# A change to a kernel

A Trainium2 kernel in raw Bass. Each change is traced through the code before it is run; then its result is given, and at the end why.

## The inputs

From the reference program:

~~~python
kernel_name = 'mk_metaformer_d1_conv_nchw128_r4_4e395d'
_drawn_inputs = setup_inputs
def setup_inputs(seed: int=0):
    np.random.seed(seed)
    _w = jnp.asarray
    def _rec_inputs():
        import jax
        import jax.numpy as jnp
        _gk = jax.random.key(seed)
        x = -7.109e-05 + 0.9999 * jax.random.normal(jax.random.fold_in(_gk, 1), (8, 32, 64, 64), jnp.float32)
        return x
    x = _rec_inputs()
    def _L0_conv_setup():
        import jax, jax.numpy as jnp
        import numpy as np
        HEADS = 4
        WS = 8
        EPS = 1e-06
        key = jax.random.key(seed)
        k1, k2, k3 = jax.random.split(key, 3)
        B, C, H, W = (8, 32, 64, 64)
        x = jax.random.normal(k1, (B, C, H, W), dtype=jnp.float32)
        norm_w = jnp.ones((C,), dtype=jnp.float32)
        norm_b = jnp.zeros((C,), dtype=jnp.float32)
        qkv_w = jax.random.normal(k2, (3 * C, C), dtype=jnp.float32) * C ** (-0.5)
        qkv_b = jnp.zeros((3 * C,), dtype=jnp.float32)
        proj_w = jax.random.normal(k3, (C, C), dtype=jnp.float32) * C ** (-0.5)
        proj_b = jnp.zeros((C,), dtype=jnp.float32)
        return {'x': x, 'norm_w': norm_w, 'norm_b': norm_b, 'qkv_w': qkv_w, 'qkv_b': qkv_b, 'proj_w': proj_w, 'proj_b': proj_b}
    _L0_conv_all = _L0_conv_setup()
    _L0_conv_in = {k: v for k, v in _L0_conv_all.items() if k in ('norm_w', 'norm_b', 'qkv_w', 'qkv_b', 'proj_w', 'proj_b')}
    del _L0_conv_all
    def _L0_ffn_setup():
        import jax, jax.numpy as jnp
        import numpy as np
        B, N, D, C, E, K = (8, 2048, 32, 32, 8, 2)
        key = jax.random.key(seed)
        k0, k1, k2 = jax.random.split(key, 3)
        x = jax.random.normal(k0, (B, N, D), dtype=jnp.float32)
        router_w = jax.random.normal(k1, (D, E), dtype=jnp.float32) * 0.05
        router_b = jnp.zeros((E,), dtype=jnp.float32)
        expert_w = jax.random.normal(k2, (E, D, C), dtype=jnp.float32) * (1.0 / np.sqrt(D))
        expert_b = jnp.zeros((E, C), dtype=jnp.float32)
        return {'x': x, 'router_w': router_w, 'router_b': router_b, 'expert_w': expert_w, 'expert_b': expert_b}
    _L0_ffn_all = _L0_ffn_setup()
    _L0_ffn_in = {k: v for k, v in _L0_ffn_all.items() if k in ('router_w', 'router_b', 'expert_w', 'expert_b')}
    del _L0_ffn_all
    return {'x': x, 'L0_conv_norm_w': _L0_conv_in['norm_w'], 'L0_conv_norm_b': _L0_conv_in['norm_b'], 'L0_conv_qkv_w': _L0_conv_in['qkv_w'], 'L0_conv_qkv_b': _L0_conv_in['qkv_b'], 'L0_conv_proj_w': _L0_conv_in['proj_w'], 'L0_conv_proj_b': _L0_conv_in['proj_b'], 'L0_ffn_router_w': _L0_ffn_in['router_w'], 'L0_ffn_router_b': _L0_ffn_in['router_b'], 'L0_ffn_expert_w': _L0_ffn_in['expert_w'], 'L0_ffn_expert_b': _L0_ffn_in['expert_b']}
def setup_inputs(seed=0):
    import zlib
    import numpy as np
    out = dict(_drawn_inputs(seed))
    spreads = {'L0_conv_norm_w': (1.0, 0.2),
     'L0_conv_norm_b': (0.0, 0.1),
     'L0_conv_qkv_b': (0.0, 0.1),
     'L0_conv_proj_b': (0.0, 0.1),
     'L0_ffn_router_b': (0.0, 0.1),
     'L0_ffn_expert_b': (0.0, 0.1)}
    factors = {}
    for name, (base, spread) in spreads.items():
        noise = np.random.default_rng([zlib.crc32(name.encode()), seed]).standard_normal(out[name].shape)
        drawn = base * np.exp(spread * noise) if base else spread * noise
        out[name] = jnp.asarray(drawn.astype(out[name].dtype))
    for name, factor in factors.items():
        out[name] = (out[name] * factor).astype(out[name].dtype)
    return out
~~~

## The kernel

This version passes the check below. Parts that the changes do not touch are left out, as marked.

~~~python
from contextlib import ExitStack
import concourse.bass as bass
from concourse import mybir
B, C, H, W = 8, 32, 64, 64
HEADS, WS, E = 4, 8, 8
D = C // HEADS
TOK = WS * WS
NW = W // WS
P = 128
IMG = P // C
GROUPS = B // IMG
CHUNK = WS * W
BANDS = H // WS
CHUNKS = GROUPS * BANDS
QUAD = 4
QUADS = CHUNKS // QUAD
PAIRS = IMG // 2
HALVES = HEADS // 2
SPLITS = 3
SCALE = float(D) ** -0.5
EPS_CONV, EPS_FFN, EPS_INST = 1e-6, 1e-5, 1e-6
WEIGHTS = (("c_centre", (P,)), ("c_mean", (C,)), ("c_spread", (QUAD, P)), ("c_eps", (3,)),
# ... lines 23 to 26 left out
FAR = -3.0e38
F32 = mybir.dt.float32
BF16 = mybir.dt.bfloat16
ALU = mybir.AluOpType
ACT = mybir.ActivationFunctionType
AX = mybir.AxisListType
def metaformer_block(nc, io):
    x_v = io["x"].rearrange("(g b) c y x -> g (b c) (y x)", b=IMG)
    out_v = io["out"].rearrange("(g b) c (n y) x -> (b c) g n (y x)", b=IMG, y=WS)
    with ExitStack() as ctx:
        def sb(name, shape, dt=F32):
            return ctx.enter_context(nc.sbuf_tensor(name, shape, dt))
        def sem(name):
            return ctx.enter_context(nc.semaphore(name))
# ... lines 41 to 47 left out
        t_norm = x_win
# ... lines 49 to 53 left out
        v_flat = v_cols[:].rearrange("p u g b n d -> p (u g b n d)")
# ... lines 55 to 65 left out
        k_sb = sb("k_sb", [P, CHUNK])
        neg_max = sb("neg_max", [P, 4, PAIRS * HEADS])
        gate_f32 = sb("gate_f32", [P, QUADS * CHUNK])
        g_work = sb("g_work", [P, 2, CHUNK])
        g_diff, g_exp = g_work[:, 0, :], g_work[:, 1, :]
        probs = late[:, :].rearrange("p (s n) -> p s n", s=4)
        o_tok = sb("o_tok", [P, 2, 16, 32])
        o_rden = sb("o_rden", [P, 2, 32])
        o_norm = sb("o_norm", [P, 2, 8, 32])
        o_chan = sb("o_chan", [P, CHUNK])
        gate_parts = sb("gate_parts", [P, SPLITS, CHUNK], BF16)
        gate_rows = sb("gate_rows", [P, QUADS * QUAD * CHUNK], BF16)
        def g3(k):
            return v_flat[:, k * CHUNK:(k + 1) * CHUNK].rearrange("p (g e) -> p g e", e=E)
        logit, logit_t, g_a, g_b, g_mask1, g_mask2, g_rest, gate_t = (
            v_flat[:, k * CHUNK:(k + 1) * CHUNK] for k in range(8))
        small = sb("small", [P, 6, CHUNK // E])
        weights = sb("weights_sb", [P, io["weights"].shape[1]])
        const, at = {}, 0
        for n, dims in WEIGHTS:
# ... lines 86 to 96 left out
        bank = [ctx.enter_context(nc.psum_tensor(f"bank{i}", [P, 512], F32)) for i in range(8)]
# ... lines 98 to 103 left out
        def norm_sems(tag):
            return {n: sem(f"{tag}_{n}") for n in
                    ("centred_ps", "squared", "var_ps", "std_ready", "rstd_ready", "rstd_ps", "normed")}
        ln1, ln2 = norm_sems("ln1"), norm_sems("ln2")
# ... lines 108 to 133 left out
        x2_done = sem("x2_done")
        logits_ps = sem("logits_ps")
        gate_step = sem("gate_step")
        gate_diff = sem("gate_diff")
        gate_part = sem("gate_part")
        gate_exp = sem("gate_exp")
        gates_in = sem("gates_in")
        x_rep_in = [sem(f"x_rep_in{u}") for u in range(2)]
# ... lines 142 to 144 left out
        summed = sem("summed")
        stored = sem("stored")
        out_free = sem("out_free")
        XC, NORMED, X2, SH, EXP, OT, SC, Y, SUM, OUT, ONE = 2, 2, 3, 2, 2, 2, 2, 2, 2, 2, 1
        GATE_OPS = 20
        block = ctx.enter_context(nc.Block())
        @block.sync
        def _(sp):
            per = BANDS // QUAD
            for q in range(QUADS):
                sp.dma_start(stage[:, q * QUAD * CHUNK:(q + 1) * QUAD * CHUNK],
                             x_v[q // per, :, (q % per) * QUAD * CHUNK:(q % per + 1) * QUAD * CHUNK]
                             ).then_inc(x_loaded[q], 16)
            def move_gates(ats):
                for j, at in enumerate(ats):
                    for s in range(SPLITS):
                        sp.dma_start(gate_rows[32 * s:32 * s + 32, bass.ds(at, CHUNK)],
                                     gate_parts[32 * j:32 * j + 32, s, :]).then_inc(gates_in, 16)
            def repeat_tokens(at, pair):
                for b in range(IMG):
                    for e in range(IMG):
                        sp.dma_start(x_rep[32 * e:32 * e + 32, pair, b, :, :].rearrange("p j n -> p (j n)"),
                                     t_norm[32 * b:32 * b + 32, bass.ds(at, 2 * CHUNK)]).then_inc(x_rep_in[pair], 16)
            sp.wait_ge(ln2["normed"], QUAD + NORMED)
            first = [j * CHUNK for j in range(QUAD)]
            repeat_tokens(first[0], 0)
            sp.wait_ge(gate_step, GATE_OPS + ONE)
            move_gates(first)
            repeat_tokens(first[2], 1)
            with sp.Fori(0, QUADS - 1) as q:
                used0 = sp.snap(q * QUAD + (2 + SUM))
                split, used1 = sp.snap(q * GATE_OPS + (2 * GATE_OPS + ONE)), sp.snap(q * QUAD + (4 + SUM))
                ats = [sp.snap(q * (QUAD * CHUNK) + (QUAD + j) * CHUNK) for j in range(QUAD)]
                sp.wait_ge(summed, used0)
                repeat_tokens(ats[0], 0)
                sp.wait_ge(gate_step, split)
                move_gates(ats)
                sp.wait_ge(summed, used1)
                repeat_tokens(ats[2], 1)
        @block.gpsimd
        def _(pool):
            pool.sem_inc(out_free, OUT)
            pool.memset(v_flat, 0.0).then_inc(filled, 1)
            pool.memset(gate_rows[:, :], 0.0).then_inc(filled, 1)
            pool.wait_ge(filled, 2)
            for b in range(2):
                pool.memset(v_cols[b * 64:b * 64 + 64, :, :, b, 1, :].rearrange("p u g d -> p (u g) d"),
                            1.0).then_inc(filled, 1)
                pool.wait_ge(filled, 3 + b)
            for q in range(QUADS):
                pool.wait_ge(x_loaded[q], 16)
                with pool.Fori(q * QUAD, (q + 1) * QUAD) as c:
                    pool.tensor_copy(
                        x_win[:, bass.ds(c * CHUNK, CHUNK)].rearrange("p (win y x) -> p win y x", win=NW, y=WS),
                        stage[:, bass.ds(c * CHUNK, CHUNK)].rearrange("p (y win x) -> p win y x", win=NW, y=WS),
                    ).then_inc(x_win_ready, 1)
            with pool.Fori(0, QUADS // 2) as i:
                for u in range(2):
                    for j in range(QUAD):
                        c = i * (2 * QUAD) + (u * QUAD + j)
                        pool.wait_ge(summed, c + 1 + SUM)
                        pool.dma_start(out_v[:, bass.ds(i, 1), u * QUAD + j, :].rearrange("p a n -> p (a n)"),
                                       out_sb[:, j % 2, :]).then_inc(stored, 16)
                        pool.wait_ge(stored, c * 16 + 16)
                        pool.sem_inc(out_free, 1)
        def centre(pe, sems, quad, j, source):
            c = quad * QUAD + j
            pe.wait_ge(sems["squared"], c + 1)
            nc.tensor.matmul(bank[j % 2][:, :], const["c_centre"][:, :], source(c),
                             start=True, stop=True).then_inc(sems["centred_ps"], 1)
        def variances(pe, sems, quad):
            pe.wait_ge(sems["std_ready"], quad + ONE)
            pe.wait_ge(sems["squared"], quad * QUAD + (QUAD + XC))
            for j in range(QUAD):
                last = nc.tensor.matmul(bank[2][32 * j:32 * j + 32, :], const["c_mean"][:, :], squares[:, j, :],
                                        start=True, stop=True)
            last.then_inc(sems["var_ps"], 1)
        def spread(pe, sems, quad, j, banks):
            c = quad * QUAD + j
            if j == 0:
                pe.wait_ge(sems["rstd_ready"], quad + (1 + ONE))
            pe.wait_ge(sems["normed"], c + (1 + NORMED - len(banks)))
            nc.tensor.matmul(bank[banks[j % len(banks)]][:, :], const["c_spread"][:, j, :], rstd[:, :],
                             start=True, stop=True).then_inc(sems["rstd_ps"], 1)
        def square(act, sems, quad, j, target):
            c = quad * QUAD + j
            act.wait_ge(sems["centred_ps"], c + 1)
            nc.scalar.activation(target[:, bass.ds(c * CHUNK, CHUNK)], bank[j % 2][:, :], ACT.Copy)
            if j == 0:
                act.wait_ge(sems["var_ps"], quad + ONE)
            nc.scalar.activation(squares[:, j, :], bank[j % 2][:, :], ACT.Square).then_inc(sems["squared"], 1)
        def deviations(act, sems, quad, eps):
            act.wait_ge(sems["var_ps"], quad + (1 + ONE))
            act.wait_ge(sems["rstd_ready"], quad + ONE)
            nc.scalar.activation(std[:, :], bank[2][:, :], ACT.Sqrt, bias=eps).then_inc(sems["std_ready"], 1)
        def reciprocals(dve, sems, quad):
            dve.wait_ge(sems["std_ready"], quad + (1 + ONE))
            dve.wait_ge(sems["rstd_ps"], quad * QUAD + ONE)
            nc.vector.reciprocal(rstd[:, :], std[:, :]).then_inc(sems["rstd_ready"], 1)
        def normalise(dve, sems, quad, j, target, banks):
            c = quad * QUAD + j
            at = bass.ds(c * CHUNK, CHUNK)
            dve.wait_ge(sems["rstd_ps"], c + (1 + ONE))
            nc.vector.tensor_tensor(target[:, at], target[:, at], bank[banks[j % len(banks)]][:, :],
                                    ALU.mult).then_inc(sems["normed"], 1)
        LN1_BANKS, LN2_BANKS = (3, 4), (3,)
        @block.tensor
        def _(pe):
            for s, k in ((proj_ps, ONE), (ln1["var_ps"], ONE), (ln2["var_ps"], ONE),
# ... lines 254 to 256 left out
            def natural(c):
                return stage[:, bass.ds(c * CHUNK, CHUNK)].rearrange("p (y win x) -> p win y x", win=NW, y=WS)
# ... lines 259 to 263 left out
            nc.tensor.matmul(bank[7][:, 0:1], const["c_wp"][:, :], const["c_vb"][:, :],
                             start=True, stop=True).then_inc(bias_ps, 1)
            variances(pe, ln1, 0)
            for q in range(1, QUADS):
# ... lines 268 to 275 left out
            def queries(m):
                pe.wait_ge(x_cur_ready, m + 1)
                pe.wait_ge(x2_done, m + 1)
                nc.tensor.matmul(bank[0][:, :], const["c_wq"][:, :], x_cur[:, :],
                                 start=True, stop=True).then_inc(q_ps, 1)
            def keys(m):
                pe.wait_ge(q_done, m + 1)
                nc.tensor.matmul(bank[0][:, :], const["c_wk"][:, :], x_cur[:, :],
                                 start=True, stop=True).then_inc(k_ps, 1)
            def values(m):
                pe.wait_ge(v_done, m * 2)
                for w in range(NW):
                    for hl in range(2):
                        last = nc.tensor.matmul(bank[1][64 * hl:64 * hl + 64, w * 64:w * 64 + 64],
                                                x_cur[:, w * TOK:w * TOK + TOK], const["c_wv"][:, hl, :],
                                                start=True, stop=True)
                last.then_inc(v_ps, 1)
# ... lines 293 to 302 left out
            def turn(n, w):
                pe.wait_ge(shifted_done, n * NW + (w + 1 + SH))
                pe.wait_ge(exp_done, n * NW + (w + 1))
                for k in range(PAIRS * HALVES):
                    last = nc.tensor.transpose(bank[4 + w % 2][:, k * P:k * P + P],
                                               shifted[:, w % 4, k * P:k * P + P], const["c_ident"][:, :])
                last.then_inc(turned_ps, 1)
# ... lines 310 to 324 left out
            def project(n, k_waits):
                pe.wait_ge(o_back, n * 2 + 2)
                pe.wait_ge(k_done, k_waits)
                nc.tensor.matmul(bank[0][:, :], const["c_wp"][:, :], o_chan[:, :],
                                 start=True, stop=True).then_inc(proj_ps, 1)
            def chunk(m, u, first=False, final=False):
                for w in range(NW):
                    score(m, u, w)
                    if not final:
                        if w == 1:
                            queries(m + 1)
                        if w == 2:
                            keys(m + 1)
                    if w >= 2:
                        turn(m, w - 2)
                    elif not first:
                        turn(m - 1, w - 2 + NW)
                    if w >= 3:
                        weigh(m, u, w - 3)
                    elif not first:
                        weigh(m - 1, 1 - u, w - 3 + NW)
                    if w == 4 and not final:
                        values(m + 1)
                    if w == 6 and not first:
                        project(m - 1, CHUNKS if final else m + 2)
# ... lines 350 to 364 left out
            pe.wait_ge(x2_done, CHUNKS + X2)
            def tokens(c):
                return act_all[:, bass.ds(c * CHUNK, CHUNK)]
            def router(quad):
                pe.wait_ge(ln2["normed"], quad * QUAD + (QUAD + NORMED))
                pe.wait_ge(ln2["std_ready"], quad + (1 + ONE))
                for j in range(QUAD):
                    last = nc.tensor.matmul(bank[2][:, :], const["c_router"][:, j, :],
                                            t_norm[:, bass.ds((quad * QUAD + j) * CHUNK, CHUNK)],
                                            start=(j == 0), stop=(j == QUAD - 1))
                last.then_inc(logits_ps, 1)
            def spread_gates(quad, j, k):
                at = (quad * QUAD + j) * CHUNK
                pe.wait_ge(scaled_done, (quad * QUAD + j) * 8 + (k + 1))
                nc.tensor.matmul(bank[4 + k % 2][:, :], gate_sel[:, k * P:(k + 1) * P], gate_rows[:, bass.ds(at, CHUNK)],
                                 start=True, stop=True).then_inc(gate_ps, 1)
            def expert(quad, j, k):
                b, eh = k // 2, k % 2
                pe.wait_ge(scaled_done, (quad * QUAD + j) * 8 + (k + 1 + SC))
                nc.tensor.matmul(bank[6 + j % 2][32 * b:32 * b + 32, :], const["c_we"][:, eh, :],
                                 scaled[:, k % 2, :], start=False, stop=(eh == 1),
                                 skip_group_check=True).then_inc(y_step, 1)
            def mixture(quad, last=False):
                pe.wait_ge(gates_in, quad * (QUAD * SPLITS * 16) + QUAD * SPLITS * 16)
                for j in range(QUAD):
                    c = quad * QUAD + j
                    pe.wait_ge(summed, c + 1)
                    nc.tensor.matmul(bank[6 + j % 2][:, :], const["c_eb"][:, j, :],
                                     gate_f32[:, bass.ds(quad * CHUNK, CHUNK)],
                                     start=True, stop=False, skip_group_check=True)
                    for k in range(2 * IMG + 1):
                        if k < 2 * IMG:
                            spread_gates(quad, j, k)
                        if k >= 1:
                            expert(quad, j, k - 1)
                        if last:
                            continue
                        if j == 0 and k < QUAD:
                            centre(pe, ln2, quad + 1, k, tokens)
                        if j == 0 and k == 6:
                            variances(pe, ln2, quad + 1)
                        if j == 1 and 1 <= k <= QUAD:
                            spread(pe, ln2, quad + 1, k - 1, LN2_BANKS)
                    if j == 1 and not last:
                        router(quad + 1)
            for j in range(QUAD):
                centre(pe, ln2, 0, j, tokens)
            variances(pe, ln2, 0)
            for j in range(QUAD):
                spread(pe, ln2, 0, j, LN2_BANKS)
            router(0)
            with pe.Fori(0, QUADS - 1) as q:
                mixture(q)
            mixture(QUADS - 1, last=True)
        @block.scalar
        def _(act):
            for sems in (ln1, ln2):
                act.sem_inc(sems["squared"], XC)
                act.sem_inc(sems["std_ready"], ONE)
# ... lines 424 to 438 left out
            def current(m):
                nc.scalar.activation(x_cur[:, :], act_all[:, bass.ds(m * CHUNK, CHUNK)], ACT.Identity,
                                     bias=inst_t[:, bass.ds(m, 1)], scale=inst_s[:, bass.ds(m, 1)]
                                     ).then_inc(x_cur_ready, 1)
            def copy_queries(m):
                act.wait_ge(q_ps, m + 1)
                act.wait_ge(q_masks, m)
                nc.scalar.activation(q_sb[:, :], bank[0][:, :], ACT.Identity, bias=qb_scaled[:, 0:1],
                                     scale=SCALE).then_inc(q_done, 1)
            def copy_keys(m):
                act.wait_ge(k_ps, m + 1)
                act.wait_ge(k_masks, m)
                nc.scalar.activation(k_sb[:, :], bank[0][:, :], ACT.Identity,
                                     bias=const["c_kb"][:, 0:1]).then_inc(k_done, 1)
            def mask_keys(m, u, h):
                if h == 0:
                    act.wait_ge(k_done, m + 1)
                one = nc.scalar.activation(k_head[:, u, h, :], k_sb[:, :], ACT.Copy,
                                           scale=const["c_masks"][:, IMG + h:IMG + h + 1])
                if h == HEADS - 1:
                    one.then_inc(k_masks, 1)
            def copy_values(m, u):
                act.wait_ge(v_ps, m + 1)
                for hl in range(2):
                    nc.scalar.activation(v_cols[64 * hl:64 * hl + 64, u, :, hl, 0, :],
                                         bank[1][64 * hl:64 * hl + 64, :].rearrange("p (g d) -> p g d", d=D),
                                         ACT.Copy).then_inc(v_done, 1)
            def exps(n, w):
                act.wait_ge(turned_ps, n * NW + (w + 1))
                nc.scalar.activation(probs[:, w % 4, :], bank[4 + w % 2][:, :], ACT.Exp).then_inc(exp_done, 1)
            def chunk(m, u, first=False, final=False):
                for w in range(NW):
                    if w >= 2:
                        exps(m, w - 2)
                    elif not first:
                        exps(m - 1, w - 2 + NW)
                    if not final:
                        if w == 0:
                            current(m + 1)
                        if w == 1:
                            copy_queries(m + 1)
                        if w == 2:
                            copy_keys(m + 1)
                        if 3 <= w < 3 + HEADS:
                            mask_keys(m + 1, 1 - u, w - 3)
                        if w == 5:
                            copy_values(m + 1, 1 - u)
# ... lines 486 to 498 left out
            chunk(CHUNKS - 1, 1, final=True)
            exps(CHUNKS - 1, NW - 2)
            exps(CHUNKS - 1, NW - 1)
            def prepare(quad):
                for j in range(QUAD):
                    square(act, ln2, quad, j, t_norm)
                deviations(act, ln2, quad, const["c_eps"][:, 1:2])
                act.wait_ge(gate_diff, quad + 1)
                nc.scalar.activation(g_exp, g_diff, ACT.Exp).then_inc(gate_exp, 1)
            prepare(0)
            with act.Fori(0, QUADS - 1) as q:
                prepare(q + 1)
        @block.vector
        def _(dve):
            for s, k in ((ln1["normed"], NORMED), (ln2["normed"], NORMED), (x2_done, X2), (o_turned, OT),
# ... lines 514 to 521 left out
            nc.vector.tensor_tensor(proj_bias[:, :], bank[7][:, 0:1], const["c_pb"][:, :],
                                    ALU.add).then_inc(biases_ready, 1)
            def statistics(quad):
                for j in range(QUAD):
                    c = quad * QUAD + j
                    dve.wait_ge(ln1["normed"], c + (1 + NORMED))
                    nc.vector.bn_stats(stats[:, bass.ds(c, 1), :].rearrange("p a s -> p (a s)"),
                                       act_all[:, bass.ds(c * CHUNK, CHUNK)]).then_inc(stats_done, 1)
            reciprocals(dve, ln1, 0)
            with dve.Fori(0, QUADS - 1) as q:
# ... lines 532 to 556 left out
            def mask_queries(m, u, b):
                dve.wait_ge(q_done, m + 1)
                one = nc.vector.tensor_scalar(q_img[:, u, :, b, :], q_sb[:, :].rearrange("p (win t) -> p win t", win=NW),
                                              const["c_masks"][:, b:b + 1], None, ALU.mult)
                if b == IMG - 1:
                    one.then_inc(q_masks, 1)
# ... lines 563 to 589 left out
            def residual(n):
                dve.wait_ge(proj_ps, n + 1 + ONE)
                at = bass.ds(n * CHUNK, CHUNK)
                nc.vector.scalar_tensor_tensor(out=act_all[:, at], in0=bank[0][:, :], scalar=proj_bias[:, 0:1],
                                               in1=x_win[:, at], op0=ALU.add, op1=ALU.add).then_inc(x2_done, 1)
            def chunk(m, u, first=False, final=False):
                for w in range(NW):
                    shift(m, w)
                    if 3 <= w < 3 + IMG and not final:
                        mask_queries(m + 1, 1 - u, w - 3)
                    if w == 3 and not first:
                        outputs(m - 1, 1)
                    if w == NW - 1:
                        if not first:
                            residual(m - 1)
                        outputs(m, 0)
# ... lines 606 to 614 left out
            residual(CHUNKS - 1)
            def wide(k):
                return small[:, k, :].unsqueeze(2).to_broadcast([P, CHUNK // E, E])
            def g(t):
                return t.rearrange("p (g e) -> p g e", e=E)
            def gates(quad, first=False):
                steps = [0]
                def link(ins):
                    steps[0] += 1
                    ins.then_inc(gate_step, 1)
                    dve.wait_ge(gate_step, quad * GATE_OPS + (steps[0] + ONE))
                v = nc.vector
                rank8 = const["c_rank"][:, :].unsqueeze(1).to_broadcast([P, CHUNK // E, E])
                dve.wait_ge(logits_ps, quad + 1)
                link(v.tensor_scalar(logit, bank[2][:, :], const["c_rb"][:, 0:1], None, ALU.add))
                link(v.transpose(logit_t, logit))
                link(v.tensor_reduce(small[:, 0, :], g(logit_t), AX.X, ALU.max))
                link(v.tensor_tensor(g(g_a), g(logit_t), wide(0), ALU.is_equal))
                link(v.tensor_tensor(g(g_b), g(g_a), rank8, ALU.mult))
                link(v.tensor_reduce(small[:, 1, :], g(g_b), AX.X, ALU.max))
                link(v.tensor_tensor(g(g_mask1), g(g_b), wide(1), ALU.is_equal))
                link(v.scalar_tensor_tensor(out=g_rest, in0=g_mask1, scalar=FAR, in1=logit_t,
                                            op0=ALU.mult, op1=ALU.add))
                link(v.tensor_reduce(small[:, 2, :], g(g_rest), AX.X, ALU.max))
                link(v.tensor_tensor(g(g_a), g(g_rest), wide(2), ALU.is_equal))
                link(v.tensor_tensor(g(g_b), g(g_a), rank8, ALU.mult))
                link(v.tensor_reduce(small[:, 3, :], g(g_b), AX.X, ALU.max))
                link(v.tensor_tensor(g(g_mask2), g(g_b), wide(3), ALU.is_equal))
                v.tensor_tensor(g(g_diff), g(logit_t), wide(0), ALU.subtract).then_inc(gate_diff, 1)
                link(v.tensor_tensor(g_a, g_mask1, g_mask2, ALU.add))
                dve.wait_ge(gate_exp, quad + 1)
                link(v.tensor_tensor(g_b, g_exp, g_a, ALU.mult))
                link(v.tensor_reduce(small[:, 4, :], g(g_b), AX.X, ALU.add))
                link(v.reciprocal(small[:, 5, :], small[:, 4, :]))
                link(v.tensor_tensor(g(gate_t), g(g_b), wide(5), ALU.mult))
                f32 = g_rest
                link(v.transpose(f32, gate_t))
                if not first:
                    dve.wait_ge(gates_in, quad * (QUAD * SPLITS * 16))
                v.tensor_copy(gate_parts[:, 0, :], f32).then_inc(gate_part, 1)
                v.tensor_copy(gate_f32[:, bass.ds(quad * CHUNK, CHUNK)], f32)
                dve.wait_ge(gate_part, quad * 3 + 1)
                v.tensor_tensor(g_a, f32, gate_parts[:, 0, :], ALU.subtract).then_inc(gate_part, 1)
                dve.wait_ge(gate_part, quad * 3 + 2)
                v.tensor_copy(gate_parts[:, 1, :], g_a).then_inc(gate_part, 1)
                dve.wait_ge(gate_part, quad * 3 + 3)
                link(v.tensor_tensor(gate_parts[:, 2, :], g_a, gate_parts[:, 1, :], ALU.subtract))
                assert steps[0] == GATE_OPS, steps
            def mixture(quad, last=False):
                for j in range(QUAD):
                    c = quad * QUAD + j
                    if j % 2 == 0:
                        dve.wait_ge(x_rep_in[j // 2], quad * (IMG * IMG * 16) + IMG * IMG * 16)
                    for k in range(2 * IMG):
                        dve.wait_ge(gate_ps, c * 8 + (k + 1))
                        dve.wait_ge(y_step, c * 8 + (k + 1))
                        nc.vector.tensor_tensor(scaled[:, k % 2, :], x_rep[:, j // 2, k // 2, j % 2, :],
                                                bank[4 + k % 2][:, :], ALU.mult).then_inc(scaled_done, 1)
                        if last:
                            continue
                        if j == 1 and 2 <= k < 2 + QUAD:
                            normalise(dve, ln2, quad + 1, k - 2, t_norm, LN2_BANKS)
                        if j == 2 and k == 1:
                            gates(quad + 1)
                    dve.wait_ge(y_step, c * 8 + (8 + Y))
                    dve.wait_ge(out_free, c + 1)
                    nc.vector.tensor_tensor(
                        out_sb[:, j % 2, :].rearrange("p (y win x) -> p win y x", win=NW, y=WS),
                        bank[6 + j % 2][:, :].rearrange("p (win y x) -> p win y x", win=NW, y=WS),
                        act_all[:, bass.ds(c * CHUNK, CHUNK)].rearrange("p (win y x) -> p win y x", win=NW, y=WS),
                        ALU.add).then_inc(summed, 1)
                    if j == 0 and not last:
                        reciprocals(dve, ln2, quad + 1)
            reciprocals(dve, ln2, 0)
            for j in range(QUAD):
                normalise(dve, ln2, 0, j, t_norm, LN2_BANKS)
            gates(0, first=True)
            with dve.Fori(0, QUADS - 1) as q:
                mixture(q)
            mixture(QUADS - 1, last=True)
def _layout(i):
    import numpy as np
    f = np.float32
    eye = np.eye(IMG, dtype=f)
    w = {k[len("L0_"):]: np.asarray(v) for k, v in i.items() if k != "x"}
    qkv = w["conv_qkv_w"].reshape(3, C, C)
    qkv_b = w["conv_qkv_b"].reshape(3, C)
    def per_image(block):
        out = np.zeros((IMG, block.shape[0], IMG, block.shape[1]), f)
        for b in range(IMG):
            out[b, :, b, :] = block
        return out.reshape(IMG * block.shape[0], IMG * block.shape[1])
    def column(v):
        return np.tile(v, IMG).reshape(P, 1)
    wv = np.zeros((IMG, C, 2, IMG, HALVES, D), f)
    for b in range(IMG):
        wv[b, :, :, b] = qkv[2].T.reshape(C, HALVES, 2, D).transpose(0, 2, 1, 3)
    eb = np.zeros((QUAD, IMG, E, QUAD, IMG, C), f)
    for j in range(QUAD):
        for b in range(IMG):
            eb[j, b, :, j, b, :] = w["ffn_expert_b"]
    spread = np.zeros((QUAD, IMG, E, QUAD, IMG, C), f)
    router = np.zeros((IMG, C, QUAD, QUAD, IMG, E), f)
    for b in range(IMG):
        for j in range(QUAD):
            router[b, :, j, j, b, :] = w["ffn_router_w"]
    gate = np.zeros((QUAD, IMG, E, IMG, 2, IMG, C), f)
    for b in range(IMG):
        for j in range(QUAD):
            spread[j, b, 0, j, b, :] = 1
        for e in range(E):
            gate[:SPLITS, b, e, b, e // 4, e % 4, :] = 1
    masks = np.zeros((IMG, HEADS, D, IMG + HEADS), f)
    for b in range(4):
        masks[b, :, :, b] = 1
        masks[:, b, :, IMG + b] = 1
    c = {
        "c_centre": per_image(np.eye(C, dtype=f) - f(1 / C)),
        "c_mean": np.repeat(per_image(np.full((C, 1), 1 / C, f)), E, axis=1),
        "c_spread": spread.reshape(P, QUAD, P),
        "c_eps": np.tile(np.array([EPS_CONV, EPS_FFN, EPS_INST], f), (P, 1)),
        "c_ident": np.eye(P, dtype=f),
        "c_wq": per_image(qkv[0].T), "c_wk": per_image(qkv[1].T), "c_wv": wv.reshape(P, 2, IMG * HALVES * D),
        "c_qb": column(qkv_b[0]), "c_kb": column(qkv_b[1]), "c_vb": column(qkv_b[2]),
        "c_wp": per_image(w["conv_proj_w"].T), "c_pb": column(w["conv_proj_b"]),
        "c_nw": column(w["conv_norm_w"]), "c_nb": column(w["conv_norm_b"]),
        "c_masks": masks.reshape(P, IMG + HEADS),
        "c_router": router.reshape(P, QUAD, P), "c_rb": np.tile(w["ffn_router_b"], P // E).reshape(P, 1),
        "c_rank": np.tile(np.arange(E, 0, -1, dtype=f), (P, 1)),
        "c_we": w["ffn_expert_w"].reshape(2, P, C).transpose(1, 0, 2),
        "c_eb": eb.reshape(P, QUAD, P),
    }
    return {"x": np.asarray(i["x"]), "gate_sel": gate.reshape(P, 2 * IMG * P),
            "weights": np.concatenate([c[n].reshape(P, -1) for n, _ in WEIGHTS], axis=1)}
def kernel(**inputs):
# ... lines 750 to 755 left out
    io = {n: nc.dram_tensor(n if n != "x" else "in_x", a.shape, _mybir.dt.from_np(a.dtype), kind="ExternalInput").ap()
          for n, a in arrays.items()}
    io["out"] = nc.dram_tensor("out_0", (B, C, H, W), _mybir.dt.float32, kind="ExternalOutput").ap()
# ... lines 759 to 762 left out
~~~

## The check

Each version is built for the chip and then run in the instruction-level simulator with its race detector on. The run must end, and the outputs must be finite and agree with the reference within bounds. A version can fail by a data race, a semaphore race, a deadlock, NaN or inf, wrong values, a read of memory that it has not written, or a refusal by the build. The simulator fills memory that was never written with NaN and refuses most reads of bytes that still belong to an earlier tile.

## Change 1, to the kernel above

~~~diff
--- before.py
+++ after.py
@@ -66,8 +66,6 @@
         k_sb = sb("k_sb", [P, CHUNK])
         neg_max = sb("neg_max", [P, 4, PAIRS * HEADS])
         gate_f32 = sb("gate_f32", [P, QUADS * CHUNK])
-        g_work = sb("g_work", [P, 2, CHUNK])
-        g_diff, g_exp = g_work[:, 0, :], g_work[:, 1, :]
         probs = late[:, :].rearrange("p (s n) -> p s n", s=4)
         o_tok = sb("o_tok", [P, 2, 16, 32])
         o_rden = sb("o_rden", [P, 2, 32])
@@ -75,11 +73,9 @@
         o_chan = sb("o_chan", [P, CHUNK])
         gate_parts = sb("gate_parts", [P, SPLITS, CHUNK], BF16)
         gate_rows = sb("gate_rows", [P, QUADS * QUAD * CHUNK], BF16)
-        def g3(k):
-            return v_flat[:, k * CHUNK:(k + 1) * CHUNK].rearrange("p (g e) -> p g e", e=E)
         logit, logit_t, g_a, g_b, g_mask1, g_mask2, g_rest, gate_t = (
             v_flat[:, k * CHUNK:(k + 1) * CHUNK] for k in range(8))
-        small = sb("small", [P, 6, CHUNK // E])
+        small = sb("small", [P, 9, CHUNK // E])
         weights = sb("weights_sb", [P, io["weights"].shape[1]])
         const, at = {}, 0
         for n, dims in WEIGHTS:
@@ -134,8 +130,6 @@
         x2_done = sem("x2_done")
         logits_ps = sem("logits_ps")
         gate_step = sem("gate_step")
-        gate_diff = sem("gate_diff")
-        gate_part = sem("gate_part")
         gate_exp = sem("gate_exp")
         gates_in = sem("gates_in")
         x_rep_in = [sem(f"x_rep_in{u}") for u in range(2)]
@@ -146,7 +140,7 @@
         stored = sem("stored")
         out_free = sem("out_free")
         XC, NORMED, X2, SH, EXP, OT, SC, Y, SUM, OUT, ONE = 2, 2, 3, 2, 2, 2, 2, 2, 2, 2, 1
-        GATE_OPS = 20
+        GATE_OPS = 26
         block = ctx.enter_context(nc.Block())
         @block.sync
         def _(sp):
@@ -165,12 +159,12 @@
                     for e in range(IMG):
                         sp.dma_start(x_rep[32 * e:32 * e + 32, pair, b, :, :].rearrange("p j n -> p (j n)"),
                                      t_norm[32 * b:32 * b + 32, bass.ds(at, 2 * CHUNK)]).then_inc(x_rep_in[pair], 16)
+            first = [j * CHUNK for j in range(QUAD)]
             sp.wait_ge(ln2["normed"], QUAD + NORMED)
-            first = [j * CHUNK for j in range(QUAD)]
             repeat_tokens(first[0], 0)
+            repeat_tokens(first[2], 1)
             sp.wait_ge(gate_step, GATE_OPS + ONE)
             move_gates(first)
-            repeat_tokens(first[2], 1)
             with sp.Fori(0, QUADS - 1) as q:
                 used0 = sp.snap(q * QUAD + (2 + SUM))
                 split, used1 = sp.snap(q * GATE_OPS + (2 * GATE_OPS + ONE)), sp.snap(q * QUAD + (4 + SUM))
@@ -247,7 +241,7 @@
             dve.wait_ge(sems["rstd_ps"], c + (1 + ONE))
             nc.vector.tensor_tensor(target[:, at], target[:, at], bank[banks[j % len(banks)]][:, :],
                                     ALU.mult).then_inc(sems["normed"], 1)
-        LN1_BANKS, LN2_BANKS = (3, 4), (3,)
+        LN1_BANKS, LN2_BANKS = (3, 4), (3, 0, 1)
         @block.tensor
         def _(pe):
             for s, k in ((proj_ps, ONE), (ln1["var_ps"], ONE), (ln2["var_ps"], ONE),
@@ -365,14 +359,15 @@
             pe.wait_ge(x2_done, CHUNKS + X2)
             def tokens(c):
                 return act_all[:, bass.ds(c * CHUNK, CHUNK)]
-            def router(quad):
-                pe.wait_ge(ln2["normed"], quad * QUAD + (QUAD + NORMED))
-                pe.wait_ge(ln2["std_ready"], quad + (1 + ONE))
-                for j in range(QUAD):
-                    last = nc.tensor.matmul(bank[2][:, :], const["c_router"][:, j, :],
-                                            t_norm[:, bass.ds((quad * QUAD + j) * CHUNK, CHUNK)],
-                                            start=(j == 0), stop=(j == QUAD - 1))
-                last.then_inc(logits_ps, 1)
+            def router(quad, j):
+                if j == 0:
+                    pe.wait_ge(ln2["normed"], quad * QUAD + (QUAD + NORMED))
+                    pe.wait_ge(ln2["std_ready"], quad + (1 + ONE))
+                one = nc.tensor.matmul(bank[2][:, :], const["c_router"][:, j, :],
+                                       t_norm[:, bass.ds((quad * QUAD + j) * CHUNK, CHUNK)],
+                                       start=(j == 0), stop=(j == QUAD - 1), skip_group_check=True)
+                if j == QUAD - 1:
+                    one.then_inc(logits_ps, 1)
             def spread_gates(quad, j, k):
                 at = (quad * QUAD + j) * CHUNK
                 pe.wait_ge(scaled_done, (quad * QUAD + j) * 8 + (k + 1))
@@ -384,38 +379,44 @@
                 nc.tensor.matmul(bank[6 + j % 2][32 * b:32 * b + 32, :], const["c_we"][:, eh, :],
                                  scaled[:, k % 2, :], start=False, stop=(eh == 1),
                                  skip_group_check=True).then_inc(y_step, 1)
-            def mixture(quad, last=False):
+            def next_norm(quad, at):
+                if at in (1, 3, 5, 7):
+                    centre(pe, ln2, quad, at // 2, tokens)
+                if at == 9:
+                    pe.wait_ge(gate_step, (quad - 1) * GATE_OPS + (1 + ONE))
+                    variances(pe, ln2, quad)
+                if at in (15, 17, 19, 21):
+                    spread(pe, ln2, quad, (at - 15) // 2, LN2_BANKS)
+                if at in (24, 26, 28, 30):
+                    router(quad, (at - 24) // 2)
+            def mixture(quad, norm_next=False):
                 pe.wait_ge(gates_in, quad * (QUAD * SPLITS * 16) + QUAD * SPLITS * 16)
                 for j in range(QUAD):
-                    c = quad * QUAD + j
-                    pe.wait_ge(summed, c + 1)
+                    pe.wait_ge(summed, quad * QUAD + (j + 1))
                     nc.tensor.matmul(bank[6 + j % 2][:, :], const["c_eb"][:, j, :],
                                      gate_f32[:, bass.ds(quad * CHUNK, CHUNK)],
                                      start=True, stop=False, skip_group_check=True)
-                    for k in range(2 * IMG + 1):
-                        if k < 2 * IMG:
-                            spread_gates(quad, j, k)
+                    for k in range(2 * IMG):
+                        spread_gates(quad, j, k)
                         if k >= 1:
                             expert(quad, j, k - 1)
-                        if last:
-                            continue
-                        if j == 0 and k < QUAD:
-                            centre(pe, ln2, quad + 1, k, tokens)
-                        if j == 0 and k == 6:
-                            variances(pe, ln2, quad + 1)
-                        if j == 1 and 1 <= k <= QUAD:
-                            spread(pe, ln2, quad + 1, k - 1, LN2_BANKS)
-                    if j == 1 and not last:
-                        router(quad + 1)
-            for j in range(QUAD):
-                centre(pe, ln2, 0, j, tokens)
-            variances(pe, ln2, 0)
-            for j in range(QUAD):
-                spread(pe, ln2, 0, j, LN2_BANKS)
-            router(0)
-            with pe.Fori(0, QUADS - 1) as q:
-                mixture(q)
-            mixture(QUADS - 1, last=True)
+                        if norm_next:
+                            next_norm(quad + 2, j * 2 * IMG + k)
+                    expert(quad, j, 2 * IMG - 1)
+            for quad in range(2):
+                for j in range(QUAD):
+                    centre(pe, ln2, quad, j, tokens)
+                if quad == 1:
+                    pe.wait_ge(gate_step, 1 + ONE)
+                variances(pe, ln2, quad)
+                for j in range(QUAD):
+                    spread(pe, ln2, quad, j, LN2_BANKS)
+                for j in range(QUAD):
+                    router(quad, j)
+            with pe.Fori(0, QUADS - 2) as q:
+                mixture(q, norm_next=True)
+            mixture(QUADS - 2)
+            mixture(QUADS - 1)
         @block.scalar
         def _(act):
             for sems in (ln1, ln2):
@@ -499,15 +500,20 @@
             chunk(CHUNKS - 1, 1, final=True)
             exps(CHUNKS - 1, NW - 2)
             exps(CHUNKS - 1, NW - 1)
-            def prepare(quad):
+            def layer_norm(quad):
                 for j in range(QUAD):
                     square(act, ln2, quad, j, t_norm)
                 deviations(act, ln2, quad, const["c_eps"][:, 1:2])
-                act.wait_ge(gate_diff, quad + 1)
-                nc.scalar.activation(g_exp, g_diff, ACT.Exp).then_inc(gate_exp, 1)
-            prepare(0)
-            with act.Fori(0, QUADS - 1) as q:
-                prepare(q + 1)
+            def gate_exps(quad):
+                act.wait_ge(gate_step, quad * GATE_OPS + (10 + ONE))
+                nc.scalar.activation(small[:, 5, :], small[:, 4, :], ACT.Exp).then_inc(gate_exp, 1)
+            layer_norm(0)
+            gate_exps(0)
+            layer_norm(1)
+            with act.Fori(0, QUADS - 2) as q:
+                gate_exps(q + 1)
+                layer_norm(q + 2)
+            gate_exps(QUADS - 1)
         @block.vector
         def _(dve):
             for s, k in ((ln1["normed"], NORMED), (ln2["normed"], NORMED), (x2_done, X2), (o_turned, OT),
@@ -617,65 +623,88 @@
                 return small[:, k, :].unsqueeze(2).to_broadcast([P, CHUNK // E, E])
             def g(t):
                 return t.rearrange("p (g e) -> p g e", e=E)
-            def gates(quad, first=False):
-                steps = [0]
-                def link(ins):
-                    steps[0] += 1
-                    ins.then_inc(gate_step, 1)
-                    dve.wait_ge(gate_step, quad * GATE_OPS + (steps[0] + ONE))
-                v = nc.vector
-                rank8 = const["c_rank"][:, :].unsqueeze(1).to_broadcast([P, CHUNK // E, E])
-                dve.wait_ge(logits_ps, quad + 1)
-                link(v.tensor_scalar(logit, bank[2][:, :], const["c_rb"][:, 0:1], None, ALU.add))
-                link(v.transpose(logit_t, logit))
-                link(v.tensor_reduce(small[:, 0, :], g(logit_t), AX.X, ALU.max))
-                link(v.tensor_tensor(g(g_a), g(logit_t), wide(0), ALU.is_equal))
-                link(v.tensor_tensor(g(g_b), g(g_a), rank8, ALU.mult))
-                link(v.tensor_reduce(small[:, 1, :], g(g_b), AX.X, ALU.max))
-                link(v.tensor_tensor(g(g_mask1), g(g_b), wide(1), ALU.is_equal))
-                link(v.scalar_tensor_tensor(out=g_rest, in0=g_mask1, scalar=FAR, in1=logit_t,
-                                            op0=ALU.mult, op1=ALU.add))
-                link(v.tensor_reduce(small[:, 2, :], g(g_rest), AX.X, ALU.max))
-                link(v.tensor_tensor(g(g_a), g(g_rest), wide(2), ALU.is_equal))
-                link(v.tensor_tensor(g(g_b), g(g_a), rank8, ALU.mult))
-                link(v.tensor_reduce(small[:, 3, :], g(g_b), AX.X, ALU.max))
-                link(v.tensor_tensor(g(g_mask2), g(g_b), wide(3), ALU.is_equal))
-                v.tensor_tensor(g(g_diff), g(logit_t), wide(0), ALU.subtract).then_inc(gate_diff, 1)
-                link(v.tensor_tensor(g_a, g_mask1, g_mask2, ALU.add))
-                dve.wait_ge(gate_exp, quad + 1)
-                link(v.tensor_tensor(g_b, g_exp, g_a, ALU.mult))
-                link(v.tensor_reduce(small[:, 4, :], g(g_b), AX.X, ALU.add))
-                link(v.reciprocal(small[:, 5, :], small[:, 4, :]))
-                link(v.tensor_tensor(g(gate_t), g(g_b), wide(5), ALU.mult))
-                f32 = g_rest
-                link(v.transpose(f32, gate_t))
-                if not first:
-                    dve.wait_ge(gates_in, quad * (QUAD * SPLITS * 16))
-                v.tensor_copy(gate_parts[:, 0, :], f32).then_inc(gate_part, 1)
-                v.tensor_copy(gate_f32[:, bass.ds(quad * CHUNK, CHUNK)], f32)
-                dve.wait_ge(gate_part, quad * 3 + 1)
-                v.tensor_tensor(g_a, f32, gate_parts[:, 0, :], ALU.subtract).then_inc(gate_part, 1)
-                dve.wait_ge(gate_part, quad * 3 + 2)
-                v.tensor_copy(gate_parts[:, 1, :], g_a).then_inc(gate_part, 1)
-                dve.wait_ge(gate_part, quad * 3 + 3)
-                link(v.tensor_tensor(gate_parts[:, 2, :], g_a, gate_parts[:, 1, :], ALU.subtract))
-                assert steps[0] == GATE_OPS, steps
-            def mixture(quad, last=False):
+            v = nc.vector
+            rank8 = const["c_rank"][:, :].unsqueeze(1).to_broadcast([P, CHUNK // E, E])
+            best, second, best_rank, second_rank, gap, e_gap, total, p_best, p_second = range(9)
+            def gates(quad, n, first=False):
+                if n == 0:
+                    dve.wait_ge(logits_ps, quad + 1)
+                else:
+                    dve.wait_ge(gate_step, quad * GATE_OPS + (n + ONE))
+                if n == 0:
+                    one = v.tensor_scalar(logit, bank[2][:, :], const["c_rb"][:, 0:1], None, ALU.add)
+                elif n == 1:
+                    one = v.transpose(logit_t, logit)
+                elif n == 2:
+                    one = v.tensor_reduce(small[:, best, :], g(logit_t), AX.X, ALU.max)
+                elif n == 3:
+                    one = v.tensor_tensor(g(g_a), g(logit_t), wide(best), ALU.is_equal)
+                elif n == 4:
+                    one = v.tensor_tensor(g(g_b), g(g_a), rank8, ALU.mult)
+                elif n == 5:
+                    one = v.tensor_reduce(small[:, best_rank, :], g(g_b), AX.X, ALU.max)
+                elif n == 6:
+                    one = v.tensor_tensor(g(g_mask1), g(g_b), wide(best_rank), ALU.is_equal)
+                elif n == 7:
+                    one = v.scalar_tensor_tensor(out=g_rest, in0=g_mask1, scalar=FAR, in1=logit_t,
+                                                 op0=ALU.mult, op1=ALU.add)
+                elif n == 8:
+                    one = v.tensor_reduce(small[:, second, :], g(g_rest), AX.X, ALU.max)
+                elif n == 9:
+                    one = v.tensor_tensor(small[:, gap, :], small[:, second, :], small[:, best, :], ALU.subtract)
+                elif n == 10:
+                    one = v.tensor_tensor(g(g_a), g(g_rest), wide(second), ALU.is_equal)
+                elif n == 11:
+                    one = v.tensor_tensor(g(g_b), g(g_a), rank8, ALU.mult)
+                elif n == 12:
+                    one = v.tensor_reduce(small[:, second_rank, :], g(g_b), AX.X, ALU.max)
+                elif n == 13:
+                    one = v.tensor_tensor(g(g_mask2), g(g_b), wide(second_rank), ALU.is_equal)
+                elif n == 14:
+                    dve.wait_ge(gate_exp, quad + 1)
+                    one = v.tensor_scalar(small[:, total, :], small[:, e_gap, :], 1.0, None, ALU.add)
+                elif n == 15:
+                    one = v.reciprocal(small[:, p_best, :], small[:, total, :])
+                elif n == 16:
+                    one = v.tensor_tensor(small[:, p_second, :], small[:, e_gap, :], small[:, p_best, :], ALU.mult)
+                elif n == 17:
+                    one = v.tensor_tensor(g(g_a), g(g_mask1), wide(p_best), ALU.mult)
+                elif n == 18:
+                    one = v.tensor_tensor(g(g_b), g(g_mask2), wide(p_second), ALU.mult)
+                elif n == 19:
+                    one = v.tensor_tensor(gate_t, g_a, g_b, ALU.add)
+                elif n == 20:
+                    one = v.transpose(g_rest, gate_t)
+                elif n == 21:
+                    one = v.tensor_copy(gate_f32[:, bass.ds(quad * CHUNK, CHUNK)], g_rest)
+                elif n == 22:
+                    if not first:
+                        dve.wait_ge(gates_in, quad * (QUAD * SPLITS * 16))
+                    one = v.tensor_copy(gate_parts[:, 0, :], g_rest)
+                elif n == 23:
+                    one = v.tensor_tensor(g_a, g_rest, gate_parts[:, 0, :], ALU.subtract)
+                elif n == 24:
+                    one = v.tensor_copy(gate_parts[:, 1, :], g_a)
+                else:
+                    one = v.tensor_tensor(gate_parts[:, 2, :], g_a, gate_parts[:, 1, :], ALU.subtract)
+                one.then_inc(gate_step, 1)
+            def mixture(quad, gate_next=False, norm_next=False):
                 for j in range(QUAD):
                     c = quad * QUAD + j
                     if j % 2 == 0:
                         dve.wait_ge(x_rep_in[j // 2], quad * (IMG * IMG * 16) + IMG * IMG * 16)
                     for k in range(2 * IMG):
+                        n = j * 2 * IMG + k
                         dve.wait_ge(gate_ps, c * 8 + (k + 1))
                         dve.wait_ge(y_step, c * 8 + (k + 1))
                         nc.vector.tensor_tensor(scaled[:, k % 2, :], x_rep[:, j // 2, k // 2, j % 2, :],
                                                 bank[4 + k % 2][:, :], ALU.mult).then_inc(scaled_done, 1)
-                        if last:
-                            continue
-                        if j == 1 and 2 <= k < 2 + QUAD:
-                            normalise(dve, ln2, quad + 1, k - 2, t_norm, LN2_BANKS)
-                        if j == 2 and k == 1:
-                            gates(quad + 1)
+                        if gate_next and n < GATE_OPS:
+                            gates(quad + 1, n)
+                        if norm_next and n == 12:
+                            reciprocals(dve, ln2, quad + 2)
+                        if norm_next and n in (16, 18, 20, 22):
+                            normalise(dve, ln2, quad + 2, (n - 16) // 2, t_norm, LN2_BANKS)
                     dve.wait_ge(y_step, c * 8 + (8 + Y))
                     dve.wait_ge(out_free, c + 1)
                     nc.vector.tensor_tensor(
@@ -683,15 +712,18 @@
                         bank[6 + j % 2][:, :].rearrange("p (win y x) -> p win y x", win=NW, y=WS),
                         act_all[:, bass.ds(c * CHUNK, CHUNK)].rearrange("p (win y x) -> p win y x", win=NW, y=WS),
                         ALU.add).then_inc(summed, 1)
-                    if j == 0 and not last:
-                        reciprocals(dve, ln2, quad + 1)
-            reciprocals(dve, ln2, 0)
-            for j in range(QUAD):
-                normalise(dve, ln2, 0, j, t_norm, LN2_BANKS)
-            gates(0, first=True)
-            with dve.Fori(0, QUADS - 1) as q:
-                mixture(q)
-            mixture(QUADS - 1, last=True)
+            def layer_norm(quad):
+                reciprocals(dve, ln2, quad)
+                for j in range(QUAD):
+                    normalise(dve, ln2, quad, j, t_norm, LN2_BANKS)
+            layer_norm(0)
+            for n in range(GATE_OPS):
+                gates(0, n, first=True)
+            layer_norm(1)
+            with dve.Fori(0, QUADS - 2) as q:
+                mixture(q, gate_next=True, norm_next=True)
+            mixture(QUADS - 2, gate_next=True)
+            mixture(QUADS - 1)
 def _layout(i):
     import numpy as np
     f = np.float32
~~~

### Trace

1. Hunks in order.
 - `g_work`, `g_diff`, `g_exp`, `g3` are removed; `small` grows from 6 to 9 rows.
 - Semaphores `gate_diff` and `gate_part` are removed; `GATE_OPS` goes from 20 to 26.
 - Sync queue: `repeat_tokens(first[2], 1)` moves ahead of the wait on `gate_step`.
 - `LN2_BANKS` becomes `(3, 0, 1)`, so ln2 spreads also write banks 0 and 1.
 - Tensor queue: `router` is split into four calls on bank 2. `next_norm(quad, at)` puts centre, variances, spread and router of quad q+2 into the 32 slots of `mixture(q)`. The prologue prepares quads 0 and 1.
 - Scalar queue: `prepare` is split into `layer_norm` and `gate_exps`, ordered `layer_norm(0)`, `gate_exps(0)`, `layer_norm(1)`, then a loop of `gate_exps(q + 1)`, `layer_norm(q + 2)`.
 - Vector queue: `gates(quad, n)` becomes 26 single steps, one per mixture slot; `reciprocals` is at slot 12, `normalise` at slots 16, 18, 20, 22.

2. Names and space. `small` grows by 3 x 64 x 4 = 768 bytes per partition, while `g_work` frees 2 x 512 x 4 = 4096, so the total shrinks. The rows are best 0, second 1, best_rank 2, second_rank 3, gap 4, e_gap 5, total 6, p_best 7, p_second 8. Row 4 is written at n=9. Row 5 is written by `nc.scalar.activation(small[:, 5, :], small[:, 4, :], ACT.Exp)` and read at n=14 after `dve.wait_ge(gate_exp, quad + 1)`. Rows 6, 7 and 8 are written at 14, 15 and 16 before use. No printed line still uses a removed name.

3. Gate chain. `gate_step` starts at ONE = 1, which the pre-change link waits also assume. Step n waits for `quad * 26 + n + 1`, that is, all n earlier steps. The sync wait of `GATE_OPS + ONE` = 27 is the end of quad 0, and `split` for q=0 is 53, the end of quad 1. Step 22 waits on `gates_in` at quad*192, which matches 4 x 3 x 16. The counts agree. Removing `gate_part` loses nothing, because steps 23 to 25 wait on `gate_step`.

4. The early token copy. `sp.wait_ge(ln2["normed"], QUAD + NORMED)` waits for 6, which is four normalised chunks; pair 1 reads chunks 2 and 3. Both are covered.

5. Does bank 3 get overwritten across quads? Within a quad j=0 and j=3 both use bank 3. The spread wait is now `normed >= c + 0`. For c=3 this is 3, so chunk 0 is normalised, which is sufficient. For c=4 it is 4, meaning only chunks 0 and 1, while bank 3 last held chunk 3. The earlier `router(0, 0)` on the same queue waited for normed >= 6, and that covers chunk 3.

6. Do the spreads collide with the centres in banks 0 and 1? Spread j=1 writes bank 0 after `variances`, which waits for `squared >= quad*4 + 6`: all four squares have been read out. The next quad's centre comes after a router wait for all four normalises. No collision follows.

7. Bank 2. Variances of quad 1 wait for `gate_step >= 2`, meaning gates(0) n=0 has read the logits. In the loop, at=9 waits for `(quad - 1) * 26 + 2`, and that step runs at slot 0 of the same mixture. The router waits for `std_ready >= quad + 2`, after the deviations read. These are ordered.

8. Prologue progress. The scalar queue blocks in `gate_exps(0)` until gates(0) n=9, which needs `router(0)` and nothing from a mixture. The tensor queue meanwhile reaches `centre` of quad 1: c=4 needs squared >= 5, c=5 needs 6, and quad 0 left squared at 2+4 = 6. c=6 needs 7, supplied by `layer_norm(1)` once `gate_exps(0)` finishes. The vector queue runs all of gates(0), then `layer_norm(1)`. The prologue ends with squared = 2+8 = 10, gate_step = 27 and logits_ps = 2.

9. First trip of the loop, q=0. Can `next_norm(2, at)` advance while the scalar queue is still in `gate_exps(1)`? The scalar queue's next line is `act.wait_ge(gate_step, quad * GATE_OPS + (10 + ONE))` with quad 1, so it needs gate_step >= 37. Only after it does `layer_norm(2)` square chunk 8.
 - Tensor, slot 1: centre c=8 needs `squared >= 9`; the value is 10, so it passes.
 - Tensor, slot 3: centre c=9 needs 10; it passes.
 - Tensor, slot 5: `spread_gates` of slot 5 and `expert` of slot 4 are issued, then centre c=10 executes `pe.wait_ge(sems["squared"], c + 1)` and needs 11. The value is 10. It blocks until chunk 8 is squared.
 - Vector: slots 0 to 5 each scale and then run gates(1, n). After slot 5, gate_step = 27 + 6 = 33. Slot 6 starts with `dve.wait_ge(gate_ps, c * 8 + (k + 1))`, a wait for 7. The tensor queue has issued six spreads, so gate_ps = 6.
 - Scalar: it needs 37 and sees 33.

10. Could anything break this ring? `squared` gains only from `square` and the initial XC = 2. `gate_ps` rises by one per `spread_gates`, and slot 6's call stands after the blocked centre in tensor program order. Although the Trainium skill says TensorE can pull LDWEIGHTS ahead of in-flight matmuls, it keeps MATMULs in program order, so the spread for slot 6 cannot pass. A pre-increment of `gate_ps` could in principle stand in the left-out lines. But the wait for `c * 8 + (k + 1)` is the exact count of the spread whose bank is read, and no offset constant is attached, unlike `SC` or `Y`; such an increment would also break the passing code. `gate_step` can reach 37 only through gates(1, 9) at slot 9, which needs gate_ps >= 10. The sync queue waits on `summed` and supplies none of these.

11. The waits that used to avoid this: formerly `prepare` squared before its exponent wait, so centres of quad+1 never depended on gates of that same iteration. Now `gate_exps(q + 1)` precedes `layer_norm(q + 2)`, while the centres stand at slots 1 to 7 and the gap step at slot 9.

12. Weighing. The access checks, the bank 3 reuse and the banks 0 and 1 sharing all close. The ring in the first trip is independent of timing: tensor waits for scalar's square of chunk 8, scalar waits for vector's gates(1, 9), and vector waits for tensor's spread of slot 6. No output chunk can be summed before it, since chunk 0 needs slots 0 to 7. The forecast is a deadlock, met early in the first `mixture`.

Verdict before the run: it deadlocks (chance of passing: 3 in 100).

### Result

The version deadlocked.

~~~text
DeadlockException: Deadlock detected!
simulate(): machine quiescent with 6 timeline(s) still parked — deadlock:
  Core 0: DVE waits for PE, PE waits for ACT, ACT waits for DVE.
  The program has branches, so an instruction said to be still to come may never run.
  Core 0: DVE is stuck at I-3121 (EventSemaphore, just before kernel.py:700): gate_ps (Sem156) is 6 and must be >= 7. PE I-1472 (Matmult, kernel.py:374) adds 1 on each pass of its loop, and PE is stuck in that loop at I-3802; 95 more instructions would add to it.
  Core 0: PE is stuck at I-3802 (FusedRegOps, just before kernel.py:207): ln2_squared (Sem117) is 10 and must be >= 11. ACT I-2437 (Activation, kernel.py:229) would add 1, but comes 5 instructions after I-2419, where ACT is stuck; 3 more instructions would add to it.
  Core 0: ACT is stuck at I-2419 (Activation, kernel.py:509): gate_step (Sem151) is 33 and must be >= 37. DVE I-3068 (TensorScalarPtr, kernel.py:635) adds 1 on each pass of its loop, and DVE is stuck in that loop at I-3121; 51 more instructions would add to it.
  Core 0: PL is stuck at I-3765 (FusedRegOps, just before kernel.py:200): summed (Sem159) is 2 and must be >= 3. DVE I-3142 (TensorTensor, kernel.py:710) would add 1, but comes 12 instructions after I-3121, where DVE is stuck; 11 more instructions would add to it.
  Core 0: SP is stuck at I-3739 (FusedRegOps, just before kernel.py:160): summed (Sem159) is 2 and must be >= 4. DVE I-3142 (TensorTensor, kernel.py:710) would add 1, but comes 12 instructions after I-3121, where DVE is stuck; 11 more instructions would add to it.
~~~

## Trying a fix

Step 9 found this ring: PE holds ln2_squared 10 of 11 at chunk 10's centre, ACT gate_step 33 of 37, DVE gate_ps 6 of 7. The scalar loop must square quad q+2 before waiting for `gate_exps(q + 1)`; swapping those calls keeps every new slot.

~~~diff
--- before.py
+++ after.py
@@ -512,6 +512,6 @@
             layer_norm(1)
             with act.Fori(0, QUADS - 2) as q:
+                layer_norm(q + 2)
                 gate_exps(q + 1)
-                layer_norm(q + 2)
             gate_exps(QUADS - 1)
         @block.vector
~~~

Squares now follow their centres. Deviations need only the variances of tensor slot 9, whose gate wait is met at vector slot 0, so reciprocals at slot 12 pass. The exponent follows, its gap ready since slot 9, before slot 14 needs it. The exponential waits longer, but no ring forms, and rows 4 and 5 of `small` stay ordered. The remaining risk is something hidden later: the early token copy or shared banks 0 and 1. Chance of passing: 88 in 100.

The patched version passed the check.

The run confirms that the swap cures the ring; the patched version was not run on a chip. It gives up no slot, only the exponent's place ahead of the squares. Two phrases in the try are too strong. "must square" names one cure: centres placed after slot 9 would also open this ring, provided that the variances, which wait for the squares, and the steps that follow them move behind those centres. "need only the variances" leaves out `act.wait_ge(sems["rstd_ready"], quad + ONE)`, met by the previous quad's reciprocals.

## Why change 1 failed

The rule is that a queue does not pass its own unmet wait, so work that an early slot needs may not stand behind a wait that only a later slot meets, where that later slot cannot be reached until the early one is done. It comes from the code and the message. Before the change, `prepare` squared ahead of its exponent wait. A chip should hang too, since the Trainium skill's page on hangs names unsatisfiable semaphore waits as a usual cause; no chip run is shown here.

The trace in hindsight. The forecast of the trace was right. Step 9 decided it, with exactly the printed values, and step 11 named the order of calls that the repair swaps. One sentence of step 3 is too wide: "Step n waits for `quad * 26 + n + 1`" does not hold for n=0, where the code waits on `logits_ps` alone; nothing in the verdict rests on it. Step 10 leaned on a guess about left-out increments of `gate_ps`; the printed value 6 after six spreads settles that no increment was hidden there. Steps 4 to 7 closed the bank and buffer doubts from the code; the patched version's pass shows no fault in those places under the simulator.

To carry over. When work for a later round is interleaved into another engine's loop, run the first trip of every queue with real semaphore values and check that no queue puts a wait on a late slot ahead of work that an earlier slot needs, where the late slot cannot be reached without the earlier one.
